# Loop-phase semaphores biased by one through a shared target helper, with the zero-target special cases folded in

A Trainium2 kernel in raw Bass, reviewed for correctness before it was run.

## The reference

~~~python
import numpy as np
import jax
import jax.numpy as jnp
def _softmax(x, axis=-1):
    return jax.nn.softmax(x, axis=axis)
def _gelu(x):
    return jax.nn.gelu(x, approximate=True)
def _silu(x):
    return jax.nn.silu(x)
def _sigmoid(x):
    return jax.nn.sigmoid(x)
def _layernorm(x, axis=-1, eps=1e-05):
    m = jnp.mean(x, axis=axis, keepdims=True)
    v = jnp.var(x, axis=axis, keepdims=True)
    return (x - m) / jnp.sqrt(v + eps)
def _scatter_add(tgt, idx, src, axis=0):
    return tgt.at[idx].add(src)
def _segment_sum(src, seg, n):
    return jax.ops.segment_sum(src, seg, n)
kernel_name = 'mk_adaln_d1_jaxref_r8_6af81f'
def setup_inputs(seed: int=0):
    np.random.seed(seed)
    _w = jnp.asarray
    def _L0_attn_setup():
        import jax, jax.numpy as jnp
        import numpy as np
        import math
        N_EMBD = 256
        N_HEADS = 16
        HEAD_DIM = N_EMBD // N_HEADS
        CTX = 256
        def alibi_bias(seq_len: int, n_heads: int) -> jnp.ndarray:
            i = jnp.arange(seq_len)[:, None]
            j = jnp.arange(seq_len)[None, :]
            pos = jnp.where(j <= i, (j - i).astype(jnp.float32), 0.0)
            slopes = 2.0 ** (-8.0 / jnp.arange(1, n_heads + 1, dtype=jnp.float32))
            return slopes[:, None, None] * pos[None, :, :]
        def causal_mask(seq_len: int) -> jnp.ndarray:
            i = jnp.arange(seq_len)[:, None]
            j = jnp.arange(seq_len)[None, :]
            return jnp.where(j > i, -jnp.inf, 0.0).astype(jnp.float32)
        key = jax.random.key(seed)
        k_x, k_qkv, k_o = jax.random.split(key, 3)
        scale = 1.0 / math.sqrt(N_EMBD)
        x = jax.random.normal(k_x, (2, CTX, N_EMBD), dtype=jnp.float32)
        W_qkv = jax.random.normal(k_qkv, (N_EMBD, 3 * N_EMBD), dtype=jnp.float32) * scale
        W_o = jax.random.normal(k_o, (N_EMBD, N_EMBD), dtype=jnp.float32) * scale
        return {'x': x, 'W_qkv': W_qkv, 'W_o': W_o}
    _L0_attn_in = _L0_attn_setup()
    def _L0_ffn_setup():
        import jax, jax.numpy as jnp
        import numpy as np
        B, S, H = (4, 256, 256)
        E = 8
        F = H // E
        TOPK = 2
        LORA_R = 16
        LORA_SCALE = 1.0
        key = jax.random.key(seed)
        ks = jax.random.split(key, 7)
        x = jax.random.normal(ks[0], (B, S, H), dtype=jnp.float32)
        G = jax.random.normal(ks[1], (H, E), dtype=jnp.float32)
        gate_w = jax.random.normal(ks[2], (E, F, H), dtype=jnp.float32) * np.float32(np.sqrt(2.0 / H))
        up_w = jax.random.normal(ks[3], (E, F, H), dtype=jnp.float32) * np.float32(np.sqrt(2.0 / H))
        down_w = jax.random.normal(ks[4], (E, H, F), dtype=jnp.float32) * np.float32(np.sqrt(2.0 / F))
        lora_A = jax.random.normal(ks[5], (E, LORA_R, H), dtype=jnp.float32) * np.float32(np.sqrt(2.0 / H))
        lora_B = jax.random.normal(ks[6], (E, H, LORA_R), dtype=jnp.float32) * np.float32(np.sqrt(2.0 / LORA_R))
        return {'x': x, 'G': G, 'gate_w': gate_w, 'up_w': up_w, 'down_w': down_w, 'lora_A': lora_A, 'lora_B': lora_B}
    _L0_ffn_in = _L0_ffn_setup()
    _L0_c = _w((lambda *s: np.random.randn(*s).astype(np.float32) * 0.05)(1, 256))
    _L0_wmod = _w((lambda *s: np.random.randn(*s).astype(np.float32) * 0.05)(256, 6 * 256) * 256 ** (-0.5))
    _d = {'L0_attn_x': _L0_attn_in['x'], 'L0_attn_W_qkv': _L0_attn_in['W_qkv'], 'L0_attn_W_o': _L0_attn_in['W_o'], 'L0_ffn_G': _L0_ffn_in['G'], 'L0_ffn_gate_w': _L0_ffn_in['gate_w'], 'L0_ffn_up_w': _L0_ffn_in['up_w'], 'L0_ffn_down_w': _L0_ffn_in['down_w'], 'L0_ffn_lora_A': _L0_ffn_in['lora_A'], 'L0_ffn_lora_B': _L0_ffn_in['lora_B'], 'L0_c': _L0_c, 'L0_wmod': _L0_wmod}
    _x0 = _d['L0_attn_x']
    _d['L0_attn_x'] = jax.random.normal(jax.random.fold_in(jax.random.key(seed), 1), (1, 2048, 256), dtype=_x0.dtype)
    del _x0
    return _d
def reference(L0_attn_x, L0_attn_W_qkv, L0_attn_W_o, L0_ffn_G, L0_ffn_gate_w, L0_ffn_up_w, L0_ffn_down_w, L0_ffn_lora_A, L0_ffn_lora_B, L0_c, L0_wmod):
    def _L0_attn_ref(x, W_qkv, W_o):
        import jax, jax.numpy as jnp
        import numpy as np
        import math
        N_EMBD = 256
        N_HEADS = 16
        HEAD_DIM = N_EMBD // N_HEADS
        CTX = 256
        def alibi_bias(seq_len: int, n_heads: int) -> jnp.ndarray:
            i = jnp.arange(seq_len)[:, None]
            j = jnp.arange(seq_len)[None, :]
            pos = jnp.where(j <= i, (j - i).astype(jnp.float32), 0.0)
            slopes = 2.0 ** (-8.0 / jnp.arange(1, n_heads + 1, dtype=jnp.float32))
            return slopes[:, None, None] * pos[None, :, :]
        def causal_mask(seq_len: int) -> jnp.ndarray:
            i = jnp.arange(seq_len)[:, None]
            j = jnp.arange(seq_len)[None, :]
            return jnp.where(j > i, -jnp.inf, 0.0).astype(jnp.float32)
        bsz, seq_len, n_embd = x.shape
        qkv = jnp.einsum('bsd,de->bse', x, W_qkv)
        q, k, v = jnp.split(qkv, 3, axis=-1)
        def to_heads(t):
            return t.reshape(bsz, seq_len, N_HEADS, HEAD_DIM).transpose(0, 2, 1, 3)
        q, k, v = (to_heads(q), to_heads(k), to_heads(v))
        attn = jnp.einsum('bhqd,bhkd->bhqk', q, k) / math.sqrt(HEAD_DIM)
        attn = attn + alibi_bias(seq_len, N_HEADS)[None] + causal_mask(seq_len)[None, None]
        attn = jax.nn.softmax(attn, axis=-1)
        y = jnp.einsum('bhqk,bhkd->bhqd', attn, v)
        y = y.transpose(0, 2, 1, 3).reshape(bsz, seq_len, n_embd)
        return jnp.einsum('bsd,de->bse', y, W_o)
    def _L0_ffn_ref(x, G, gate_w, up_w, down_w, lora_A, lora_B):
        import jax, jax.numpy as jnp
        import numpy as np
        B, S, H = (4, 256, 256)
        E = 8
        F = H // E
        TOPK = 2
        LORA_R = 16
        LORA_SCALE = 1.0
        scores = jax.nn.softmax(jnp.einsum('bsh,he->bse', x, G), axis=-1)
        value, indices = jax.lax.top_k(scores, TOPK)
        onehot = jax.nn.one_hot(indices, E, dtype=value.dtype)
        w = jnp.einsum('bsk,bske->bse', value, onehot)
        gate = jax.nn.silu(jnp.einsum('bsh,efh->bsef', x, gate_w))
        up = jnp.einsum('bsh,efh->bsef', x, up_w)
        gated = gate * up
        out = jnp.einsum('bsef,bse,ehf->bsh', gated, w, down_w)
        lr = jnp.einsum('bsh,erh->bser', x, lora_A)
        out = out + LORA_SCALE * jnp.einsum('bser,bse,ehr->bsh', lr, w, lora_B)
        return out
    x = L0_attn_x
    mod = (_silu(L0_c) @ L0_wmod).reshape(L0_c.shape[0], 6, 1, -1)
    sa, ca, ga, sb, cb, gb = (mod[:, 0], mod[:, 1], mod[:, 2], mod[:, 3], mod[:, 4], mod[:, 5])
    ga = (2 * (ga >= 0) - 1) * jnp.maximum(jnp.abs(ga), 0.25)
    gb = (2 * (gb >= 0) - 1) * jnp.maximum(jnp.abs(gb), 0.25)
    h = _layernorm(x, axis=-1) * (1 + ca) + sa
    x = x + ga * _L0_attn_ref(h, L0_attn_W_qkv, L0_attn_W_o)
    h = _layernorm(x, axis=-1) * (1 + cb) + sb
    x = x + gb * _L0_ffn_ref(h, L0_ffn_G, L0_ffn_gate_w, L0_ffn_up_w, L0_ffn_down_w, L0_ffn_lora_A, L0_ffn_lora_B)
    return x
_drawn_inputs = setup_inputs
def setup_inputs(seed=0):
    import zlib
    import numpy as np
    out = dict(_drawn_inputs(seed))
    spreads = {}
    factors = {}
    for name, (base, spread) in spreads.items():
        noise = np.random.default_rng([zlib.crc32(name.encode()), seed]).standard_normal(out[name].shape)
        drawn = base * np.exp(spread * noise) if base else spread * noise
        out[name] = jnp.asarray(drawn.astype(out[name].dtype))
    for name, factor in factors.items():
        out[name] = (out[name] * factor).astype(out[name].dtype)
    return out
~~~

## The kernel before

This version passed the check below.

Parts that the change does not touch are left out, as marked.

~~~python
import numpy as np
import concourse.bass as bass
from concourse import mybir
from contextlib import ExitStack
SEQ, DM, HEADS, HD = 2048, 256, 16, 16
TOK = 128
TILE = 512
TILES = SEQ // TILE
SUBS = TILE // TOK
HPI = HEADS // SUBS
CH = DM // 128
EXPERTS, FF, RANK = 8, 32, 16
GU = 2 * EXPERTS * FF
LORA = EXPERTS * RANK
LR = LORA + EXPERTS
DOWN = (EXPERTS * FF + LORA) // 128
EPS = 1e-5
PARTS = 3
PAIRS = [(0, 0), (0, 1), (1, 0), (0, 2), (2, 0), (1, 1)]
ROW_QK = 4 * PARTS
ROW_SHIFT = ROW_QK + len(PAIRS) * HD
ROW_END = ROW_SHIFT + PARTS
VC = PARTS * HD + 1
MASKED = -1e30
CHUNK = 2 * TILE
PRING, LRING = 8, 4
LAG = 4
SPLIT_ON_VECTOR = [set(), set(), {2}, {0, 2, 4, 6}]
SCALE = 1.0 / HD ** 0.5
# ... lines 30 to 48 left out
FFN_STEPS = ["y", "yT", "proj", "norm", "hT", "route", "select", "gate", "gated", "gT", "down", "out"]
def turn(attend, scan, feed):
# ... lines 51 to 54 left out
    for i in range(slots):
# ... lines 56 to 65 left out
        if n and i >= LAG:
            steps.append(("mix", i - LAG))
    if scan is not None:
        steps.append(("shift", 0))
    return steps
STAGES = ([(None, 0, None)]
          + [(t, t + 1 if t + 1 < TILES else None, t - 1 if t else None) for t in range(TILES)]
          + [(None, None, TILES - 1)])
FFN_LINKS = 14
SHIFT_LINKS = 5
def decoder_layer(nc, x, c_cols, wmod, wqkv, wo, w_lr, w_gu, w_down, alibi_k, alibi_q, ident,
                  mask_q, mask_k, out):
    f32, bf16, f16 = mybir.dt.float32, mybir.dt.bfloat16, mybir.dt.float16
    ALU, ACT, AX = mybir.AluOpType, mybir.ActivationFunctionType, mybir.AxisListType
    x_t = x.rearrange("(t s p) d -> t p s d", s=SUBS, p=TOK)
    scratch = nc.dram_tensor("qk_parts", [2, PARTS, DM, SEQ], bf16, kind="Internal").ap()
    ctx = ExitStack()
    with ctx:
        def sb(name, shape, dt):
            return ctx.enter_context(nc.sbuf_tensor(name, shape, dt))
        def sem(name):
            return ctx.enter_context(nc.semaphore(name))
        ka = sb("ka", [128, HEADS, SEQ], bf16)
        qa = sb("qa", [128, 2, HEADS, TILE], bf16)
        vp = sb("vp", [128, SEQ // TOK, HEADS, VC], bf16)
        probs = sb("probs", [128, PRING, CHUNK], f32)
        probs_lo = sb("probs_lo", [128, LRING, CHUNK], f16)
        yraw = sb("yraw", [128, 2, SUBS, HEADS, VC], f32)
        wo_sb = sb("wo_sb", [128, CH, DM], f32)
        w_lr_sb = sb("w_lr_sb", [128, CH, LR], f32)
        w_gu_sb = sb("w_gu_sb", [128, CH, GU], f32)
        w_down_sb = sb("w_down_sb", [128, DOWN, DM], f32)
# ... lines 98 to 106 left out
        res = sb("res", [128, DM], f32)
        rden = sb("rden", [128, HEADS], f32)
        stats = sb("stats", [128, SUBS, 6], f32)
        mv = sb("mv", [128, SUBS, 2], f32)
# ... lines 111 to 137 left out
        bank = ctx.enter_context(nc.psum_tensor("bank", [128, 8, 512], f32))
        st = [bank[:, 2 * b:2 * b + 2, :].rearrange("p a b -> p (a b)") for b in range(2)]
        SCAN, MIX, MISC = 4, 6, 7
# ... lines 141 to 159 left out
        qk_mid = sem("qk_mid")
        qk_lo = sem("qk_lo")
        v_psum = sem("v_psum")
        v_hi = sem("v_hi")
        v_mid = sem("v_mid")
        v_lo = sem("v_lo")
        stored = [sem(f"stored{b}") for b in range(2)]
        k_rows = [sem(f"k_rows{t}") for t in range(TILES)]
        q_rows = [sem(f"q_rows{t}") for t in range(TILES)]
        scan_psum = sem("scan_psum")
        scan_max = sem("scan_max")
        shift_own = sem("shift_own")
        shift_parts = sem("shift_parts")
        shift_psum = sem("shift_psum")
        shift_sb = sem("shift_sb")
        shift_in = sem("shift_in")
        scores_psum = sem("scores_psum")
        exp_done = sem("exp_done")
        split_v = sem("split_v")
        split_g = sem("split_g")
        mixed = sem("mixed")
        y_out = sem("y_out")
        xd_in = sem("xd_in")
        ffn_own = sem("ffn_own")
        y_ready = sem("y_ready")
        yT_psum = sem("yT_psum")
        yT_ready = sem("yT_ready")
        proj_psum = sem("proj_psum")
        x1_var = sem("x1_var")
        rstd2 = sem("rstd2")
        n2 = sem("n2")
        n2T_psum = sem("n2T_psum")
        h2T_ready = sem("h2T_ready")
        route_psum = sem("route_psum")
        route_max = sem("route_max")
        route_exp = sem("route_exp")
        lora_done = sem("lora_done")
        gu_psum = sem("gu_psum")
        tanh_done = sem("tanh_done")
        gated = sem("gated")
        gT_psum = sem("gT_psum")
        gT_ready = sem("gT_ready")
        down_psum = sem("down_psum")
        res_ready = sem("res_ready")
        res_out = sem("res_out")
        unread = sem("unread")
        def wait_alone(engine, semaphore, value):
            engine.wait_ge(semaphore, value)
            engine.sem_inc(unread, 1)
        def pair(a):
            return a.rearrange("p (s h d) -> p s h d", s=2, d=HD)
        def v_part(n, a):
            return vp[:, 2 * n:2 * n + 2, :, HD * a:HD * (a + 1)]
        def at(base, per_turn, u, k):
            return u * per_turn + (base + k)
        block = ctx.enter_context(nc.Block())
        @block.sync
        def _(sp):
            sp.dma_start(silc[:, 0, :], c_cols).then_inc(w_mod, 16)
            sp.dma_start(xin[:, 0, :, :], x_t[0]).then_inc(x_in[0], 16)
            sp.dma_start(idf[:, :], ident).then_inc(consts, 16)
            sp.dma_start(wmod_sb, wmod).then_inc(w_mod, 16)
            sp.dma_start(wqkv_sb, wqkv).then_inc(w_in, 16)
            sp.dma_start(xin[:, 1, :, :], x_t[1]).then_inc(x_in[1], 16)
# ... lines 224 to 230 left out
            sp.dma_start(w_gu_sb[:, :, :], w_gu).then_inc(w_rest, 16)
            for t in range(TILES):
                for j in range(2 * CH):
                    n = 2 * CH * t + j
# ... lines 235 to 255 left out
            def shift_load(t, u):
                wait_alone(sp, shift_sb, at(SUBS * t, 1, u, 1))
                for p in range(PARTS):
                    sp.dma_start(
                        qa[ROW_SHIFT + p:ROW_SHIFT + p + 1, t % 2, bass.ds(u * HPI, HPI), :],
                        shift_rows[HPI * SUBS * p:HPI * SUBS * (p + 1), :]).then_inc(shift_in, 16)
                wait_alone(sp, shift_in, at(16 * PARTS * SUBS * t, 16 * PARTS, u, 16 * PARTS))
            for attend, scan, feed in STAGES:
                with sp.Fori(0, SUBS) as u:
                    if feed is not None:
                        if feed > 0:
                            wait_alone(sp, res_ready, at(SUBS * feed, 1, u, 0))
                        else:
                            wait_alone(sp, res_ready, u)
                        sp.dma_start(xd[:, :], x[bass.ds(u * TOK + feed * TILE, TOK), :]).then_inc(xd_in, 16)
                    if feed is not None:
                        wait_alone(sp, res_ready, at(SUBS * feed, 1, u, 1))
                        sp.dma_start(out[bass.ds(u * TOK + feed * TILE, TOK), :], res[:, :]).then_inc(res_out, 16)
                        wait_alone(sp, res_out, at(16 * SUBS * feed, 16, u, 16))
                    if scan is not None:
                        shift_load(scan, u)
                    if attend is not None and attend + 2 < TILES:
                        t = attend + 2
                        wait_alone(sp, scores_psum, at(chunks_before(attend), HPI * chunks_of(attend), u,
                                                   HPI * chunks_of(attend)))
                        for i, (pq, _) in enumerate(PAIRS):
                            sp.dma_start(qa[ROW_QK + HD * i:ROW_QK + HD * (i + 1), t % 2, bass.ds(u * HPI, HPI), :],
                                         scratch[0, pq, bass.ds(u * HPI * HD, HPI * HD), TILE * t:TILE * (t + 1)]
                                         .rearrange("(h d) t -> d h t", d=HD)).then_inc(q_rows[t], 16)
                        sp.dma_start(qa[0:ROW_QK, t % 2, bass.ds(u * HPI, HPI), :],
                                     alibi_q[:, bass.ds(u * HPI, HPI), TILE * t:TILE * (t + 1)])\
                            .then_inc(q_rows[t], 16)
            sp.wait_ge(res_out, 16 * SUBS * TILES)
        @block.gpsimd
        def _(pool):
            pool.memset(minus_half[:, :], -0.5).then_inc(made, 1)
            pool.memset(e16[:, :], -1.0).then_inc(made, 1)
            pool.memset(top2[:, :], -1.0).then_inc(made, 1)
            pool.memset(shift[:, :], 0.0).then_inc(made, 1)
            pool.memset(vp[:, :, :, VC - 1:VC], 1.0).then_inc(made, 1)
            def inverse_std(t):
                pool.wait_ge(var1, t + 1)
                pool.tensor_tensor(rstd[:, :], ve[:, :], minus_half[:, :], ALU.pow).then_inc(rstd1, 1)
            pool.wait_ge(made, 5)
            inverse_std(0)
            for t in range(TILES):
                for j in range(2 * CH):
                    n = 2 * CH * t + j
                    pool.wait_ge(qk_mid, n + 1)
                    pool.tensor_tensor(parts[:, n % 2, 2, :], resid[:, j % 2, :], parts[:, n % 2, 1, :],
                                       ALU.subtract).then_inc(qk_lo, 1)
                if t + 1 < TILES:
                    inverse_std(t + 1)
                for b in range(2):
                    n = 2 * t + b
                    pool.wait_ge(v_mid, n + 1)
                    pool.tensor_tensor(v_part(n, 2), pair(resid[:, 2 + b, :]), v_part(n, 1),
                                       ALU.subtract).then_inc(v_lo, 1)
            for attend, scan, feed in STAGES:
                with pool.Fori(0, SUBS) as u:
                    for step, i in turn(attend, scan, feed):
                        if step == "split":
                            t, nc_ = attend, chunks_of(attend)
                            hh, j = i // nc_, i % nc_
                            if j in SPLIT_ON_VECTOR[t]:
                                continue
                            w = chunk_width(t, j)
                            pool.wait_ge(exp_done, at(chunks_before(t), HPI * nc_, u, i + 1))
                            if t or i >= LRING:
                                pool.wait_ge(mixed, at(chunks_before(t), HPI * nc_, u, i + 1 - LRING))
                            else:
                                pool.wait_ge(mixed, u * (HPI * nc_))
                            p = probs[:, i % PRING, 0:w]
                            pool.tensor_tensor(probs_lo[:, i % LRING, 0:w], p, p.bitcast(bf16)[:, 1::2],
                                               ALU.subtract).then_inc(split_g, 1)
                        elif step == "norm":
                            pool.wait_ge(x1_var, at(SUBS * feed, 1, u, 1))
                            pool.tensor_tensor(rstd[:, 0:1], ve[:, 0:1], minus_half[:, 0:1],
                                               ALU.pow).then_inc(rstd2, 1)
        @block.scalar
        def _(act):
            act.wait_ge(w_mod, 32)
            act.activation(silc[:, 1, :], silc[:, 0, :], ACT.Tanh, scale=0.5).then_inc(sil_th, 1)
            for t in range(TILES):
                act.wait_ge(hT_psum, SUBS * (t + 1))
                if t == 0:
# ... lines 342 to 353 left out
                for b in range(2):
                    n = 2 * t + b
                    act.wait_ge(v_psum, n + 1)
                    act.activation(v_part(n, 0), pair(bank[:, 6 + b, :]), ACT.Copy).then_inc(v_hi, 1)
            act.wait_ge(v_lo, 2 * TILES)
            act.wait_ge(mod_ready, 2)
            for attend, scan, feed in STAGES:
                with act.Fori(0, SUBS) as u:
                    for step, i in turn(attend, scan, feed):
                        if step == "scores":
                            t, nc_ = attend, chunks_of(attend)
                            j = i % nc_
                            w = chunk_width(t, j)
                            if t or i >= PRING:
                                act.wait_ge(mixed, at(chunks_before(t), HPI * nc_, u, i + 1 - PRING))
                            else:
                                act.wait_ge(mixed, u * (HPI * nc_))
                            act.wait_ge(scores_psum, at(chunks_before(t), HPI * nc_, u, i + 1))
                            act.activation(probs[:, i % PRING, 0:w], st[i % 2][:, 0:w], ACT.Exp,
                                           scale=SCALE).then_inc(exp_done, 1)
                        elif step == "mix" and (i + 1) % chunks_of(attend) == 0:
                            t, nc_ = attend, chunks_of(attend)
                            hh = i // nc_
                            act.wait_ge(mixed, at(chunks_before(t), HPI * nc_, u, i + 1))
                            act.activation(yraw[:, t % 2, :, u * HPI + hh, :],
                                           bank[:, MIX, 0:SUBS * VC].rearrange("p (s v) -> p s v", v=VC),
                                           ACT.Copy).then_inc(y_out, 1)
                        elif step == "yT":
                            act.wait_ge(yT_psum, at(SUBS * feed, 1, u, 1))
                            act.activation(tT[:, :, :].rearrange("p c t -> p (c t)"), bank[:, MISC, 0:DM],
                                           ACT.Copy).then_inc(yT_ready, 1)
                        elif step == "hT":
                            act.wait_ge(n2T_psum, at(SUBS * feed, 1, u, 1))
                            for c in range(CH):
                                act.activation(tT[:, c, :], bank[:, MISC, TOK * c:TOK * (c + 1)], ACT.Identity,
                                               scale=modc[:, 2, c:c + 1], bias=modc[:, 3, c:c + 1])\
                                    .then_inc(h2T_ready, 1)
                        elif step == "route":
                            act.wait_ge(route_max, at(SUBS * feed, 1, u, 1))
                            act.activation(e16[:, 0:EXPERTS], bank[:, MISC, LORA:LR], ACT.Exp,
                                           bias=rsm[:, 0:1], accum_out=rsm[:, 1:2]).then_inc(route_exp, 1)
                        elif step == "gate":
                            act.wait_ge(gu_psum, at(SUBS * feed, 1, u, 1))
                            act.activation(g[:, 0:EXPERTS * FF], bank[:, MISC, 0:EXPERTS * FF], ACT.Tanh,
                                           scale=0.5).then_inc(tanh_done, 1)
                        elif step == "gT":
                            act.wait_ge(gT_psum, at(SUBS * feed, 1, u, 1))
                            act.activation(gT[:, :, :].rearrange("p c t -> p (c t)"),
                                           bank[:, MISC, 0:DOWN * TOK], ACT.Copy).then_inc(gT_ready, 1)
                        elif step == "shift":
                            act.wait_ge(shift_psum, at(SUBS * scan, 1, u, 1))
                            act.wait_ge(shift_in, at(16 * PARTS * SUBS * scan, 16 * PARTS, u, 0))
                            act.activation(shift_rows[:, :],
                                           bank[0:PARTS * HPI * SUBS, MISC, 0:TOK // 2].bitcast(bf16),
                                           ACT.Copy).then_inc(shift_sb, 1)
        @block.vector
        def _(dve):
# ... lines 411 to 477 left out
            for attend, scan, feed in STAGES:
                with dve.Fori(0, SUBS) as u:
                    k = [0]
                    def ffn_link(ins, wait=dve.wait_ge):
                        k[0] += 1
                        ins.then_inc(ffn_own, 1)
                        wait(ffn_own, at(FFN_LINKS * SUBS * feed, FFN_LINKS, u, k[0]))
                    def alone(semaphore, value):
                        wait_alone(dve, semaphore, value)
                    for step, i in turn(attend, scan, feed):
                        if step == "scan":
                            r, c = (i // (scan + 1)), i % (scan + 1)
                            w = TILE if c < scan else TOK * (r % SUBS + 1)
                            dve.wait_ge(scan_psum, at(maxes_before(scan), HPI * SUBS * (scan + 1), u, i + 1))
                            dve.tensor_reduce(part_max[:, r, c:c + 1], bank[:, SCAN + i % 2, 0:w], AX.X,
                                              ALU.max).then_inc(scan_max, 1)
                        elif step == "shift":
                            kk = [0]
                            def shift_link(ins):
                                kk[0] += 1
                                ins.then_inc(shift_own, 1)
                                dve.wait_ge(shift_own, at(SHIFT_LINKS * SUBS * scan, SHIFT_LINKS, u, kk[0]))
                            dve.wait_ge(scan_max, at(maxes_before(scan), HPI * SUBS * (scan + 1), u,
                                                     HPI * SUBS * (scan + 1)))
                            shift_link(dve.tensor_reduce(neg_max[:, 0, :], part_max[:, :, 0:scan + 1], AX.X,
                                                         ALU.max, negate=True))
                            n = HPI * SUBS
                            dve.wait_ge(shift_psum, at(SUBS * scan, 1, u, 0))
                            shift_link(dve.tensor_copy(shift[:, 0:n], neg_max[:, 0, :]))
                            shift_link(dve.tensor_tensor(neg_max[:, 1, :], neg_max[:, 0, :], shift[:, 0:n],
# ... lines 508 to 512 left out
                        elif step == "split":
                            t, nc_ = attend, chunks_of(attend)
                            j = i % nc_
                            if j not in SPLIT_ON_VECTOR[t]:
                                continue
                            w = chunk_width(t, j)
                            dve.wait_ge(exp_done, at(chunks_before(t), HPI * nc_, u, i + 1))
                            dve.wait_ge(mixed, at(chunks_before(t), HPI * nc_, u, i + 1 - LRING))
                            p = probs[:, i % PRING, 0:w]
                            dve.tensor_tensor(probs_lo[:, i % LRING, 0:w], p, p.bitcast(bf16)[:, 1::2],
                                              ALU.subtract).then_inc(split_v, 1)
                        elif step == "y":
                            dve.wait_ge(y_out, HEADS * (feed + 1))
                            ys = yraw[:, feed % 2, u, :, :]
                            dve.reciprocal(rden[:, :], ys[:, :, VC - 1])
                            ffn_link(dve.tensor_reduce(
                                yn[:, :].rearrange("p (h d) -> p h d", d=HD),
                                ys[:, :, 0:VC - 1].rearrange("p h (a d) -> p h d a", a=PARTS), AX.X, ALU.add))
                            yh = yn[:, :].rearrange("p (h d) -> p h d", d=HD)
                            dve.tensor_tensor(yh, yh, rden[:, :].unsqueeze(2).broadcast_to((128, HEADS, HD)),
                                              ALU.mult).then_inc(y_ready, 1)
                        elif step == "proj":
                            dve.wait_ge(xd_in, at(16 * SUBS * feed, 16, u, 16))
                            dve.wait_ge(proj_psum, at(SUBS * feed, 1, u, 1))
                            ffn_link(dve.tensor_tensor(xd[:, :], bank[:, MISC, 0:DM], xd[:, :], ALU.add))
                            ffn_link(dve.bn_stats(stats[:, 0, :], xd[:, :]), alone)
                            ffn_link(dve.bn_aggr(mv[:, 0, :], stats[:, 0, :]))
                            dve.tensor_scalar(ve[:, 0:1], mv[:, 0, 1:2], EPS, None, ALU.add).then_inc(x1_var, 1)
                        elif step == "norm":
                            dve.wait_ge(rstd2, at(SUBS * feed, 1, u, 1))
                            dve.tensor_scalar(yn[:, :], xd[:, :], mv[:, 0, 0:1], rstd[:, 0:1],
                                              ALU.subtract, ALU.mult).then_inc(n2, 1)
                        elif step == "route":
                            dve.wait_ge(route_psum, at(SUBS * feed, 1, u, 1))
                            dve.tensor_reduce(rsm[:, 0:1], bank[:, MISC, LORA:LR], AX.X, ALU.max,
                                              negate=True).then_inc(route_max, 1)
                        elif step == "select":
                            dve.wait_ge(route_exp, at(SUBS * feed, 1, u, 1))
                            dve.reciprocal(rsm[:, 2:3], rsm[:, 1:2])
                            ffn_link(dve.max(top8[:, :], e16[:, 0:EXPERTS]))
# ... lines 553 to 560 left out
                            dve.tensor_tensor(
                                g[:, EXPERTS * FF:].rearrange("p (e r) -> p e r", r=RANK),
                                bank[:, MISC, 0:LORA].rearrange("p (e r) -> p e r", r=RANK),
                                wexp[:, 1, :].unsqueeze(2).broadcast_to((128, EXPERTS, RANK)),
                                ALU.mult).then_inc(lora_done, 1)
                        elif step == "gated":
                            gg = g[:, 0:EXPERTS * FF]
                            dve.wait_ge(tanh_done, at(SUBS * feed, 1, u, 1))
                            ffn_link(dve.scalar_tensor_tensor(out=gg, in0=gg, scalar=1.0,
                                                              in1=bank[:, MISC, 0:EXPERTS * FF],
# ... lines 571 to 575 left out
                        elif step == "out":
                            dve.wait_ge(down_psum, at(SUBS * feed, 1, u, 1))
                            dve.wait_ge(res_out, at(16 * SUBS * feed, 16, u, 0))
                            ffn_link(dve.tensor_tensor(res[:, :], bank[:, MISC, 0:DM], xd[:, :], ALU.add))
                            dve.tensor_copy(rsm[:, 0:1], rsm[:, 0:1]).then_inc(res_ready, 1)
                    assert feed is None or k[0] == FFN_LINKS, k[0]
        @block.tensor
        def _(pe):
# ... lines 584 to 596 left out
            for t in range(TILES):
# ... lines 598 to 616 left out
                for s in range(SUBS):
# ... lines 618 to 625 left out
                    if s % 2:
                        ins.then_inc(v_psum, 1)
            pe.wait_ge(qk_mid, 2 * CH * TILES)
            pe.wait_ge(v_lo, 2 * TILES)
            pe.wait_ge(mod_ready, 3)
            pe.wait_ge(fill, 32)
            pe.wait_ge(made, 5)
            for attend, scan, feed in STAGES:
                if scan is not None:
                    pe.wait_ge(k_rows[scan], 16 * len(PAIRS))
                    pe.wait_ge(q_rows[scan], 16 * (len(PAIRS) + 1) * (1 if scan < 2 else SUBS))
                with pe.Fori(0, SUBS) as u:
                    for step, i in turn(attend, scan, feed):
                        if step == "scores":
                            t, nc_ = attend, chunks_of(attend)
                            hh, j = i // nc_, i % nc_
                            h = u * HPI + hh
                            if i == 0:
                                pe.wait_ge(shift_in, at(16 * PARTS * SUBS * t, 16 * PARTS, u, 16 * PARTS))
                            if t or i >= 2:
                                pe.wait_ge(exp_done, at(chunks_before(t), HPI * nc_, u, i - 1))
                            else:
                                pe.wait_ge(exp_done, u * (HPI * nc_))
                            for kb, sub, b, col, w in chunk_blocks(t, j):
                                o = bank[:, 2 * (i % 2) + b, col:col + w]
                                diag = kb >= SUBS * t
                                if diag:
                                    pe.matmul(o[:, 0:TOK], idb[:, :], mask_k_sb[:, :],
                                              start=True, stop=False, skip_group_check=True)
                                ins = pe.matmul(o, ka[0:ROW_END, h, TOK * kb:TOK * (kb + 1)],
                                                qa[0:ROW_END, t % 2, h, TOK * sub:TOK * sub + w],
                                                start=not diag, stop=True, skip_group_check=diag)
                            ins.then_inc(scores_psum, 1)
                        elif step == "mix":
                            t, nc_ = attend, chunks_of(attend)
                            hh, j = i // nc_, i % nc_
                            h = u * HPI + hh
                            if j == 0:
                                pe.wait_ge(y_out, at(HEADS * t, HPI, u, hh))
                            for low in range(2):
                                if low:
                                    vector = j in SPLIT_ON_VECTOR[t]
                                    per = splits_before(t, nc_, vector)
                                    pe.wait_ge(split_v if vector else split_g,
                                               at(all_splits_before(t, vector), HPI * per, u,
                                                  hh * per + splits_before(t, j, vector) + 1))
                                elif i >= 0:
                                    pe.wait_ge(exp_done, at(chunks_before(t), HPI * nc_, u, i + 1))
                                for kb, sub, b, col, w in chunk_blocks(t, j):
                                    for q in range(w // TOK):
                                        a = TILE * b + col + TOK * q
                                        if low:
                                            p = probs_lo[:, i % LRING, a:a + TOK]
                                        else:
                                            p = probs[:, i % PRING, a:a + TOK].bitcast(bf16)[:, 1::2]
                                        s = sub + q
                                        ins = pe.matmul(bank[:, MIX, VC * s:VC * (s + 1)], p, vp[:, kb, h, :],
                                                        start=(j == 0 and not low and kb == 0 and s == 0),
                                                        stop=bool(low) and kb == SUBS * t + min(s, 2),
                                                        skip_group_check=True)
                            ins.then_inc(mixed, 1)
                        elif step == "scan":
                            r, c = i // (scan + 1), i % (scan + 1)
                            h, s = u * HPI + r // SUBS, r % SUBS
                            w = TILE if c < scan else TOK * (s + 1)
                            if scan or i >= 2:
                                pe.wait_ge(scan_max, at(maxes_before(scan), HPI * SUBS * (scan + 1), u, i - 1))
                            else:
                                pe.wait_ge(scan_max, u * (HPI * SUBS * (scan + 1)))
                            o = bank[:, SCAN + i % 2, :]
                            diag = c == scan
                            if diag:
                                pe.matmul(o[:, w - TOK:w], idb[:, :], mask_q_sb[:, :],
                                          start=True, stop=False, skip_group_check=True)
                            pe.matmul(o[:, 0:w], qa[0:ROW_SHIFT, scan % 2, h, TOK * s:TOK * (s + 1)],
                                      ka[0:ROW_SHIFT, h, TILE * c:TILE * c + w],
                                      start=not diag, stop=True, skip_group_check=diag).then_inc(scan_psum, 1)
                        elif step == "shift":
                            pe.wait_ge(shift_own, at(SHIFT_LINKS * SUBS * scan, SHIFT_LINKS, u, SHIFT_LINKS))
                            if feed is not None:
                                pe.wait_ge(res_ready, at(SUBS * feed, 1, u, 1))
                            else:
                                pe.wait_ge(shift_sb, at(SUBS * scan, 1, u, 0))
                            pe.transpose(bank[:, MISC, 0:TOK // 2].bitcast(bf16), shift[:, :],
                                         idb[:, :]).then_inc(shift_psum, 1)
                        elif step == "yT":
                            pe.wait_ge(y_ready, at(SUBS * feed, 1, u, 1))
                            if scan is not None:
                                pe.wait_ge(shift_sb, at(SUBS * scan, 1, u, 0))
                            else:
                                pe.wait_ge(shift_sb, SUBS * TILES)
                                if feed:
                                    pe.wait_ge(res_ready, at(SUBS * feed, 1, u, 0))
                            for c in range(CH):
                                ins = pe.transpose(bank[:, MISC, TOK * c:TOK * (c + 1)],
                                                   yn[:, 128 * c:128 * (c + 1)], idf[:, :])
                            ins.then_inc(yT_psum, 1)
                        elif step == "proj":
                            pe.wait_ge(yT_ready, at(SUBS * feed, 1, u, 1))
                            for c in range(CH):
                                ins = pe.matmul(bank[:, MISC, 0:DM], tT[:, c, :], wo_sb[:, c, :],
                                                start=(c == 0), stop=(c == CH - 1))
                            ins.then_inc(proj_psum, 1)
                        elif step == "hT":
                            pe.wait_ge(n2, at(SUBS * feed, 1, u, 1))
                            for c in range(CH):
                                ins = pe.transpose(bank[:, MISC, TOK * c:TOK * (c + 1)],
                                                   yn[:, 128 * c:128 * (c + 1)], idf[:, :])
                            ins.then_inc(n2T_psum, 1)
                        elif step == "route":
                            pe.wait_ge(h2T_ready, at(CH * SUBS * feed, CH, u, CH))
                            for c in range(CH):
                                ins = pe.matmul(bank[:, MISC, 0:LR], tT[:, c, :], w_lr_sb[:, c, :],
                                                start=(c == 0), stop=(c == CH - 1))
                            ins.then_inc(route_psum, 1)
                        elif step == "gate":
                            pe.wait_ge(lora_done, at(SUBS * feed, 1, u, 1))
                            for c in range(CH):
                                ins = pe.matmul(bank[:, MISC, 0:GU], tT[:, c, :], w_gu_sb[:, c, :],
                                                start=(c == 0), stop=(c == CH - 1))
                            ins.then_inc(gu_psum, 1)
                        elif step == "gT":
                            pe.wait_ge(ffn_own, at(FFN_LINKS * SUBS * feed, FFN_LINKS, u, FFN_LINKS - 1))
                            for c in range(DOWN):
                                ins = pe.transpose(bank[:, MISC, TOK * c:TOK * (c + 1)],
                                                   g[:, 128 * c:128 * (c + 1)], idf[:, :])
                            ins.then_inc(gT_psum, 1)
                        elif step == "down":
                            pe.wait_ge(gT_ready, at(SUBS * feed, 1, u, 1))
                            for c in range(DOWN):
                                ins = pe.matmul(bank[:, MISC, 0:DM], gT[:, c, :], w_down_sb[:, c, :],
                                                start=(c == 0), stop=(c == DOWN - 1))
                            ins.then_inc(down_psum, 1)
def constants():
    bf = np.dtype("bfloat16")
# ... lines 761 to 787 left out
def kernel(L0_attn_x, L0_attn_W_qkv, L0_attn_W_o, L0_ffn_G, L0_ffn_gate_w, L0_ffn_up_w, L0_ffn_down_w,
# ... lines 789 to 812 left out
    aps = {n: nc.dram_tensor(n, a.shape, mybir.dt.from_np(a.dtype), kind="ExternalInput").ap()
           for n, a in arrays.items()}
    aps["out"] = nc.dram_tensor("out", (SEQ, DM), mybir.dt.float32, kind="ExternalOutput").ap()
# ... lines 816 to 819 left out
~~~

## The change

Every semaphore waited on inside the `Fori` loops is created through `loop_sem`, and the GpSimd queue raises each of them to 1 before it does anything else. The helper `at` adds the same 1 to every loop target, so no wait in the loops has a target of zero. Waits that were spelled by hand, such as `u * (HPI * nc_)` or the `feed > 0` branch on the sync queue, go through the same helper. The data flow, the buffers and the order of work stay the same.

~~~diff
--- before.py
+++ after.py
@@ -84,8 +84,12 @@
         def sb(name, shape, dt):
             return ctx.enter_context(nc.sbuf_tensor(name, shape, dt))
         def sem(name):
             return ctx.enter_context(nc.semaphore(name))
+        loop_sems = []
+        def loop_sem(name):
+            loop_sems.append(sem(name))
+            return loop_sems[-1]
         ka = sb("ka", [128, HEADS, SEQ], bf16)
         qa = sb("qa", [128, 2, HEADS, TILE], bf16)
         vp = sb("vp", [128, SEQ // TOK, HEADS, VC], bf16)
         probs = sb("probs", [128, PRING, CHUNK], f32)
@@ -165,44 +169,44 @@
         v_lo = sem("v_lo")
         stored = [sem(f"stored{b}") for b in range(2)]
         k_rows = [sem(f"k_rows{t}") for t in range(TILES)]
         q_rows = [sem(f"q_rows{t}") for t in range(TILES)]
-        scan_psum = sem("scan_psum")
-        scan_max = sem("scan_max")
-        shift_own = sem("shift_own")
-        shift_parts = sem("shift_parts")
-        shift_psum = sem("shift_psum")
-        shift_sb = sem("shift_sb")
-        shift_in = sem("shift_in")
-        scores_psum = sem("scores_psum")
-        exp_done = sem("exp_done")
-        split_v = sem("split_v")
-        split_g = sem("split_g")
-        mixed = sem("mixed")
-        y_out = sem("y_out")
-        xd_in = sem("xd_in")
-        ffn_own = sem("ffn_own")
-        y_ready = sem("y_ready")
-        yT_psum = sem("yT_psum")
-        yT_ready = sem("yT_ready")
-        proj_psum = sem("proj_psum")
-        x1_var = sem("x1_var")
-        rstd2 = sem("rstd2")
-        n2 = sem("n2")
-        n2T_psum = sem("n2T_psum")
-        h2T_ready = sem("h2T_ready")
-        route_psum = sem("route_psum")
-        route_max = sem("route_max")
-        route_exp = sem("route_exp")
-        lora_done = sem("lora_done")
-        gu_psum = sem("gu_psum")
-        tanh_done = sem("tanh_done")
-        gated = sem("gated")
-        gT_psum = sem("gT_psum")
-        gT_ready = sem("gT_ready")
-        down_psum = sem("down_psum")
-        res_ready = sem("res_ready")
-        res_out = sem("res_out")
+        scan_psum = loop_sem("scan_psum")
+        scan_max = loop_sem("scan_max")
+        shift_own = loop_sem("shift_own")
+        shift_parts = loop_sem("shift_parts")
+        shift_psum = loop_sem("shift_psum")
+        shift_sb = loop_sem("shift_sb")
+        shift_in = loop_sem("shift_in")
+        scores_psum = loop_sem("scores_psum")
+        exp_done = loop_sem("exp_done")
+        split_v = loop_sem("split_v")
+        split_g = loop_sem("split_g")
+        mixed = loop_sem("mixed")
+        y_out = loop_sem("y_out")
+        xd_in = loop_sem("xd_in")
+        ffn_own = loop_sem("ffn_own")
+        y_ready = loop_sem("y_ready")
+        yT_psum = loop_sem("yT_psum")
+        yT_ready = loop_sem("yT_ready")
+        proj_psum = loop_sem("proj_psum")
+        x1_var = loop_sem("x1_var")
+        rstd2 = loop_sem("rstd2")
+        n2 = loop_sem("n2")
+        n2T_psum = loop_sem("n2T_psum")
+        h2T_ready = loop_sem("h2T_ready")
+        route_psum = loop_sem("route_psum")
+        route_max = loop_sem("route_max")
+        route_exp = loop_sem("route_exp")
+        lora_done = loop_sem("lora_done")
+        gu_psum = loop_sem("gu_psum")
+        tanh_done = loop_sem("tanh_done")
+        gated = loop_sem("gated")
+        gT_psum = loop_sem("gT_psum")
+        gT_ready = loop_sem("gT_ready")
+        down_psum = loop_sem("down_psum")
+        res_ready = loop_sem("res_ready")
+        res_out = loop_sem("res_out")
         unread = sem("unread")
         def wait_alone(engine, semaphore, value):
             engine.wait_ge(semaphore, value)
             engine.sem_inc(unread, 1)
@@ -210,9 +214,9 @@
             return a.rearrange("p (s h d) -> p s h d", s=2, d=HD)
         def v_part(n, a):
             return vp[:, 2 * n:2 * n + 2, :, HD * a:HD * (a + 1)]
         def at(base, per_turn, u, k):
-            return u * per_turn + (base + k)
+            return u * per_turn + (base + k + 1)
         block = ctx.enter_context(nc.Block())
         @block.sync
         def _(sp):
             sp.dma_start(silc[:, 0, :], c_cols).then_inc(w_mod, 16)
@@ -262,12 +266,9 @@
                 wait_alone(sp, shift_in, at(16 * PARTS * SUBS * t, 16 * PARTS, u, 16 * PARTS))
             for attend, scan, feed in STAGES:
                 with sp.Fori(0, SUBS) as u:
                     if feed is not None:
-                        if feed > 0:
-                            wait_alone(sp, res_ready, at(SUBS * feed, 1, u, 0))
-                        else:
-                            wait_alone(sp, res_ready, u)
+                        wait_alone(sp, res_ready, at(SUBS * feed, 1, u, 0))
                         sp.dma_start(xd[:, :], x[bass.ds(u * TOK + feed * TILE, TOK), :]).then_inc(xd_in, 16)
                     if feed is not None:
                         wait_alone(sp, res_ready, at(SUBS * feed, 1, u, 1))
                         sp.dma_start(out[bass.ds(u * TOK + feed * TILE, TOK), :], res[:, :]).then_inc(res_out, 16)
@@ -284,11 +285,13 @@
                                          .rearrange("(h d) t -> d h t", d=HD)).then_inc(q_rows[t], 16)
                         sp.dma_start(qa[0:ROW_QK, t % 2, bass.ds(u * HPI, HPI), :],
                                      alibi_q[:, bass.ds(u * HPI, HPI), TILE * t:TILE * (t + 1)])\
                             .then_inc(q_rows[t], 16)
-            sp.wait_ge(res_out, 16 * SUBS * TILES)
+            sp.wait_ge(res_out, at(16 * SUBS * TILES, 0, 0, 0))
         @block.gpsimd
         def _(pool):
+            for s in loop_sems:
+                pool.sem_inc(s, 1)
             pool.memset(minus_half[:, :], -0.5).then_inc(made, 1)
             pool.memset(e16[:, :], -1.0).then_inc(made, 1)
             pool.memset(top2[:, :], -1.0).then_inc(made, 1)
             pool.memset(shift[:, :], 0.0).then_inc(made, 1)
@@ -323,9 +326,9 @@
                             pool.wait_ge(exp_done, at(chunks_before(t), HPI * nc_, u, i + 1))
                             if t or i >= LRING:
                                 pool.wait_ge(mixed, at(chunks_before(t), HPI * nc_, u, i + 1 - LRING))
                             else:
-                                pool.wait_ge(mixed, u * (HPI * nc_))
+                                pool.wait_ge(mixed, at(0, HPI * nc_, u, 0))
                             p = probs[:, i % PRING, 0:w]
                             pool.tensor_tensor(probs_lo[:, i % LRING, 0:w], p, p.bitcast(bf16)[:, 1::2],
                                                ALU.subtract).then_inc(split_g, 1)
                         elif step == "norm":
@@ -366,9 +369,9 @@
                             w = chunk_width(t, j)
                             if t or i >= PRING:
                                 act.wait_ge(mixed, at(chunks_before(t), HPI * nc_, u, i + 1 - PRING))
                             else:
-                                act.wait_ge(mixed, u * (HPI * nc_))
+                                act.wait_ge(mixed, at(0, HPI * nc_, u, 0))
                             act.wait_ge(scores_psum, at(chunks_before(t), HPI * nc_, u, i + 1))
                             act.activation(probs[:, i % PRING, 0:w], st[i % 2][:, 0:w], ACT.Exp,
                                            scale=SCALE).then_inc(exp_done, 1)
                         elif step == "mix" and (i + 1) % chunks_of(attend) == 0:
@@ -521,9 +524,9 @@
                             p = probs[:, i % PRING, 0:w]
                             dve.tensor_tensor(probs_lo[:, i % LRING, 0:w], p, p.bitcast(bf16)[:, 1::2],
                                               ALU.subtract).then_inc(split_v, 1)
                         elif step == "y":
-                            dve.wait_ge(y_out, HEADS * (feed + 1))
+                            dve.wait_ge(y_out, at(HEADS * (feed + 1), 0, 0, 0))
                             ys = yraw[:, feed % 2, u, :, :]
                             dve.reciprocal(rden[:, :], ys[:, :, VC - 1])
                             ffn_link(dve.tensor_reduce(
                                 yn[:, :].rearrange("p (h d) -> p h d", d=HD),
@@ -644,9 +647,9 @@
                                 pe.wait_ge(shift_in, at(16 * PARTS * SUBS * t, 16 * PARTS, u, 16 * PARTS))
                             if t or i >= 2:
                                 pe.wait_ge(exp_done, at(chunks_before(t), HPI * nc_, u, i - 1))
                             else:
-                                pe.wait_ge(exp_done, u * (HPI * nc_))
+                                pe.wait_ge(exp_done, at(0, HPI * nc_, u, 0))
                             for kb, sub, b, col, w in chunk_blocks(t, j):
                                 o = bank[:, 2 * (i % 2) + b, col:col + w]
                                 diag = kb >= SUBS * t
                                 if diag:
@@ -690,9 +693,9 @@
                             w = TILE if c < scan else TOK * (s + 1)
                             if scan or i >= 2:
                                 pe.wait_ge(scan_max, at(maxes_before(scan), HPI * SUBS * (scan + 1), u, i - 1))
                             else:
-                                pe.wait_ge(scan_max, u * (HPI * SUBS * (scan + 1)))
+                                pe.wait_ge(scan_max, at(0, HPI * SUBS * (scan + 1), u, 0))
                             o = bank[:, SCAN + i % 2, :]
                             diag = c == scan
                             if diag:
                                 pe.matmul(o[:, w - TOK:w], idb[:, :], mask_q_sb[:, :],
@@ -712,11 +715,10 @@
                             pe.wait_ge(y_ready, at(SUBS * feed, 1, u, 1))
                             if scan is not None:
                                 pe.wait_ge(shift_sb, at(SUBS * scan, 1, u, 0))
                             else:
-                                pe.wait_ge(shift_sb, SUBS * TILES)
-                                if feed:
-                                    pe.wait_ge(res_ready, at(SUBS * feed, 1, u, 0))
+                                pe.wait_ge(shift_sb, at(SUBS * TILES, 0, 0, 0))
+                                pe.wait_ge(res_ready, at(SUBS * feed, 1, u, 0))
                             for c in range(CH):
                                 ins = pe.transpose(bank[:, MISC, TOK * c:TOK * (c + 1)],
                                                    yn[:, 128 * c:128 * (c + 1)], idf[:, :])
                             ins.then_inc(yT_psum, 1)
~~~

## The check

The check is the build for the chip, then a run in the instruction-level simulator with its race detector on. The run must end, and the outputs must be finite and agree with the reference within bounds. The ways it can end:

A. it passes
B. a data race: two accesses to the same memory (SBUF, PSUM or DRAM) that nothing orders, a PSUM bank conflict among them
C. a semaphore race: a wait that different increments can meet, or an increment or clear that is not ordered with a wait and can change what the wait sees
D. deadlock or hang: instructions wait on each other for ever, whether the build finds the cycle, the simulator stops, or the run times out
E. NaN or inf turns up in an output or on the way
F. wrong values: finite, but they differ from the reference by more than the check allows
G. a read of memory that was never written or still holds another tile's data, or an access out of bounds
H. the build refuses the kernel: no space, an operand or instruction that the hardware rules do not allow, or a check of the builder such as low-precision accumulation
I. the chip stops the program with an error

## The review, before the run

The change touches only semaphore arithmetic. It is right if every wait on a biased semaphore carries the extra 1, no other wait does, and the extra increment is ordered before the real ones.

**Coverage of the waits.**
- Sync: `shift_sb`, `shift_in`, both `res_ready` waits, `res_out` and `scores_psum` use `at`. The final wait becomes 16·4·4+1 = 257, against 16 stores of 16 plus the bias.
- GpSimd: `exp_done`, both `mixed` forms and `x1_var` use `at`.
- Scalar: `mixed`, `scores_psum`, `yT_psum`, `n2T_psum`, `route_max`, `gu_psum`, `gT_psum`, `shift_psum` and `shift_in` use it.
- Vector: `y_out` becomes `at(HEADS * (feed + 1), 0, 0, 0)`, which is 17 for feed 0. `ffn_link` and `shift_link` already used `at`, as do the remaining visible waits.
- Tensor: `split_v`/`split_g`, `y_out`, `shift_own`, `h2T_ready` and `ffn_own` use `at`. The two rewritten fallbacks are `u * per + 1`.
- `k_rows`, `q_rows`, `made`, `v_lo`, `mod_ready`, `fill` and `qk_mid` are not in `loop_sems`, and their waits are raw.
- `shift_parts` has no visible wait, so an extra count there is harmless.
- The unseen lines inside the loops are the tails of `shift` and `gated` and the middle of `select`. `FFN_LINKS` and `SHIFT_LINKS` are consistent with pure link chains there. A raw wait hidden in those lines would pass one count early.

**Removed branches.**
- `if feed:` in `yT` ran only with `scan is None`. `STAGES` gives feed 2 and 3 there, so dropping it changes nothing.
- The sync branch for feed 0 waited on `u` and now waits on `u + 1`, which is the same point under the bias.

**Order of the bias against the real increments.** Each biased semaphore now has the GpSimd `sem_inc`, and most also have a producer on another queue. If a producer could run first, two real increments could meet a target meant for the bias plus one.
- Tensor passes `pe.wait_ge(made, 5)` before the loops. The five memsets that feed `made` follow the `sem_inc` run in GpSimd program order.
- Scalar passes `act.wait_ge(v_lo, 2 * TILES)`, which GpSimd raises much later.
- Vector's first loop increment follows a `scan_psum` wait that needs a matmul issued after `made`.
- Sync's first loop DMA follows `shift_sb` at 2, so it follows Scalar.
- `split_g` and `rstd2` belong to GpSimd itself.

The PSUM page of the Trainium skill warns that a sequencer increment placed after an engine instruction can fire early. Here the `sem_inc` comes first, so that hazard does not apply.

**Waits with target 1.** At u = 0, `mixed`, `exp_done`, `scan_max`, `shift_in`, `res_out` and `res_ready` are met by the bias alone. In each case the first real increment depends on what follows the wait, or arrives later and cannot replace the already ordered bias.

**Deadlock.** The bias has no wait in front of it, so it always lands. Relative targets are the same as in the passing version. At scan 0, u = 3, the `shift_in` target is 3·48+48+1 = 193, against 12 DMAs of 16 plus 1.

**Buffers, banks, numerics.** No operand, bank or slot changed. The ordering that protects `probs`, `probs_lo`, `st`, `shift_rows`, `xd` and `res` is the same once the bias is subtracted.

**Builder.** `sem_inc` already builds on Sync and Vector through `wait_alone`; GpSimd is new. The loop variable `s` collides with nothing in that function.

**Least trust: `shift_in`, `xd_in` and `res_out`.** They are DMA semaphores that now start at 1 and are waited at 16n+1. The DMA page of the Trainium skill advises a dedicated semaphore that is zero at first DMA use and waits at multiples of 16. Arithmetically the full 16 per transfer is still required, since 16n+1 cannot be reached with any counted transfer incomplete once the bias has landed. A strict check on mixed increments could still object, as a semaphore race or as a build refusal.

Chances: A 76%, B 2%, C 10%, D 4%, E 0.5%, F 1%, G 0.5%, H 5%, I 1%.

Forecast: A

## The result

The version passed the check.

## Which parts matter

Each of these was run through the same check:

- the change without its part at lines 169 to 214 (from `scan_psum = sem("scan_psum")`) of the kernel before: passed the check
- the change without its part at lines 266 to 291 (from `if feed > 0:`) of the kernel before: deadlocked ("DeadlockException: Deadlock detected! / simulate(): machine quiescent with 8 timeline(s) still parked — deadlock: /   core 0 I-156: parked on SemWait { wait: SyncWait { sync_type: semaphore, id: 141, ant_name: Some("shift_sb"), wait_mode: sem_ge_reg, wait_value: None, wait_reg: Some("SP_tmp_153") }, receive_overhead_ns: 0 }")
- the change without its part at lines 694 to 718 (from `pe.wait_ge(scan_max, u * (HPI * SUBS * (scan + 1)))`) of the kernel before: passed the check

## Why

Subtract 1 from every biased count and each visible loop wait is the wait of the passing kernel. That needs three things: the seed, the shifted targets, and a seed that lands before any real increment it could be confused with.

**Seed and targets belong together.** Two runs show this from opposite sides.
- Without the part holding the `loop_sem` renames and the `at` return line, `loop_sems` is empty and `at` adds nothing. The seeding loop then does nothing, and `at(0, HPI * nc_, u, 0)` is `u * (HPI * nc_)` again. That version passed, so the bias is not needed for a pass.
- Without the part that holds `pool.sem_inc(s, 1)`, the targets are shifted and no seed arrives. That version deadlocked.

**The deadlock in code order.** In the first stage, `(None, 0, None)`, the tensor queue's first loop wait is for `scan_max` at `at(0, HPI * SUBS * (scan + 1), u, 0)`, which is 1 for `u` = 0. The matmul that raises `scan_psum` comes after it. On the vector queue the wait for `scan_psum`, target 2, comes before the `tensor_reduce` that raises `scan_max`. With no seed both counts are 0, so each queue waits for an increment that stands behind the other's wait.

The tool names the sync queue, parked on `shift_sb`. By code order that is downstream: `shift_sb` needs the Scalar `shift` step, which needs `shift_psum`, then `shift_own`, then `scan_max`. The same Scalar step also waits for `shift_in` at 1, which Sync raises behind that `shift_sb` wait, so without the seed a second cycle stands there. The message prints one parked timeline of the eight, so the root comes from reading the code.

**Order of the seed.** GpSimd runs `sem_inc` first, ahead of the memsets that raise `made`. Tensor passes `pe.wait_ge(made, 5)` before its loops and Scalar passes `act.wait_ge(v_lo, 2 * TILES)`. Vector's and Sync's first visible biased increments follow from those two queues. A real increment that overtook the seed could let different increments meet one target, which the check counts as a semaphore race; a late seed lowers the count, so by itself it makes a wait later, not earlier. No such version was run.

**Two waits have slack.** Without the part from the `scan_max` line on, two tensor waits stay raw while their semaphores are seeded, so each is one count loose. That version passed.
- `scan_max` at scan 0: for a trip after the first, raw `u * (HPI * SUBS * (scan + 1))` allows one reduce of the previous trip to be outstanding. Tensor's own `shift` step already waited for all five `shift_own` links of that trip, and Vector starts those only after the full `scan_max` count. The trip-start wait is therefore redundant after the first trip, and in the first trip 0 and 1 are both met.
- `shift_sb` against `SUBS * TILES`: 16 with a seed means 15 real copies, so the last `shift` copy out of bank `MISC` is not covered by this wait. A later `exp_done` wait on Tensor could cover it, since Scalar's next exponentials follow its `shift` copy in queue order. The place of `yT` in `turn` is left out, so the evidence does not settle which line does it.

**The folded branches.** `at(SUBS * feed, 1, u, 0)` for feed 0 is `u` plus the bias. `if feed:` stood where `scan` is `None`, and `STAGES` gives feed 2 and 3 there, so removing it changes nothing.

**A slip that might have broken it.** Leaving `HEADS * (feed + 1)` raw would leave that wait one `yraw` copy short; the printed code does not settle whether another line covers it. This was not run.

## On a chip

The DMA page of the Trainium skill asks that a semaphore used by DMAs be 0 at first DMA use and be waited on in multiples of 16; `shift_in`, `xd_in` and `res_out` start at 1 and are waited on at 16n + 1. The simulator accepted that, and the counts still need the full 16 of each transfer, but no run on a chip is shown.

## The review in hindsight

The forecast was right. Two steps decided it: the list of waits set against `loop_sems`, and the paragraph "Order of the bias against the real increments", which traced each queue other than GpSimd back to `made` or `v_lo`. The remark "The bias has no wait in front of it, so it always lands" names the condition that the run without the seed then removed, with a deadlock as the result.

The place given the least trust, DMA semaphores starting at 1, drew no objection from the build or the race detector.

One limit is real: the review compared targets but did not ask which waits had slack. Tensor's end-of-trip `shift_own` wait shows, before any run, that the converted `scan_max` wait at trip start would lose no order even if left raw. The review's test, that every wait carries the extra 1, was stricter than this kernel needs.

## What to carry to other kernels

When semaphores are given a starting bias, treat the seed, the shared target helper and every hand-written wait as one change: shifted targets without the seed deadlocked here at the first mutual wait. Check that the seed is ordered before each producer's first real increment. A pass does not prove that every wait was converted, because two waits left one count loose also passed; convert every wait, and for one found loose, find whether another line gives the same order. Semaphores that DMAs use are a separate case: the DMA page asks that those be 0 at first DMA use, as the section above says, though the simulator accepted a start at 1 here. In a deadlock report, walk back from the parked wait that is named, as it may only be downstream.
